# A change to a kernel

A Trainium2 kernel in raw Bass. Each change is traced through the code before it is run; then its result is given, and at the end why.

## The inputs

From the reference program:

~~~python
kernel_name = 'mk_recurrent_d1_jaxref_r4_1a1044'
_drawn_inputs = setup_inputs
def setup_inputs(seed: int=0):
    np.random.seed(seed)
    _w = jnp.asarray
    def _L0_attn_setup():
        import jax, jax.numpy as jnp
        import numpy as np
        BASE_THETA = 0.5
        K_DOP = 0.2
        K_NOR = 0.15
        K_SERO = 0.1
        DIM = 256
        key = jax.random.key(seed)
        ks = jax.random.split(key, 9)
        scale = 1.0 / np.sqrt(DIM)
        x = jax.random.normal(ks[0], (2, 512, DIM), dtype=jnp.float32)
        Wq = jax.random.normal(ks[1], (DIM, DIM), dtype=jnp.float32) * scale
        bq = jnp.zeros((DIM,), dtype=jnp.float32)
        Wk = jax.random.normal(ks[2], (DIM, DIM), dtype=jnp.float32) * scale
        bk = jnp.zeros((DIM,), dtype=jnp.float32)
        Wv = jax.random.normal(ks[3], (DIM, DIM), dtype=jnp.float32) * scale
        bv = jnp.zeros((DIM,), dtype=jnp.float32)
        Wo = jax.random.normal(ks[4], (DIM, DIM), dtype=jnp.float32) * scale
        bo = jnp.zeros((DIM,), dtype=jnp.float32)
        return {'x': x, 'Wq': Wq, 'bq': bq, 'Wk': Wk, 'bk': bk, 'Wv': Wv, 'bv': bv, 'Wo': Wo, 'bo': bo}
    _L0_attn_in = _L0_attn_setup()
    def _L0_ffn_setup():
        import jax, jax.numpy as jnp
        import numpy as np
        B, S, D, E, H = (4, 512, 256, 8, 1024)
        key = jax.random.key(seed)
        ks = jax.random.split(key, 7)
        scale_d = 1.0 / np.sqrt(D)
        scale_h = 1.0 / np.sqrt(H)
        return {'x': jax.random.normal(ks[0], (B, S, D), dtype=jnp.float32), 'Wr': jax.random.uniform(ks[1], (D, E), jnp.float32, -scale_d, scale_d), 'br': jnp.zeros((E,), jnp.float32), 'W1': jax.random.uniform(ks[2], (E, D, H), jnp.float32, -scale_d, scale_d), 'b1': jax.random.uniform(ks[3], (E, H), jnp.float32, -scale_d, scale_d), 'W2': jax.random.uniform(ks[4], (E, H, D), jnp.float32, -scale_h, scale_h), 'b2': jax.random.uniform(ks[5], (E, D), jnp.float32, -scale_h, scale_h)}
    _L0_ffn_in = _L0_ffn_setup()
    _d = {'L0_attn_x': _L0_attn_in['x'], 'L0_attn_Wq': _L0_attn_in['Wq'], 'L0_attn_bq': _L0_attn_in['bq'], 'L0_attn_Wk': _L0_attn_in['Wk'], 'L0_attn_bk': _L0_attn_in['bk'], 'L0_attn_Wv': _L0_attn_in['Wv'], 'L0_attn_bv': _L0_attn_in['bv'], 'L0_attn_Wo': _L0_attn_in['Wo'], 'L0_attn_bo': _L0_attn_in['bo'], 'L0_ffn_Wr': _L0_ffn_in['Wr'], 'L0_ffn_br': _L0_ffn_in['br'], 'L0_ffn_W1': _L0_ffn_in['W1'], 'L0_ffn_b1': _L0_ffn_in['b1'], 'L0_ffn_W2': _L0_ffn_in['W2'], 'L0_ffn_b2': _L0_ffn_in['b2']}
    _x0 = _d['L0_attn_x']
    _d['L0_attn_x'] = jax.random.normal(jax.random.fold_in(jax.random.key(seed), 1), (4, 1024, 256), dtype=_x0.dtype)
    del _x0
    return _d
def setup_inputs(seed=0):
    import zlib
    import numpy as np
    out = dict(_drawn_inputs(seed))
    spreads = {'L0_attn_bq': (0.0, 0.8),
     'L0_attn_bk': (0.0, 0.8),
     'L0_attn_bv': (0.0, 0.8),
     'L0_attn_bo': (0.0, 0.8),
     'L0_ffn_br': (0.0, 0.612)}
    factors = {'L0_attn_Wq': 4.104,
     'L0_attn_Wk': 3.927,
     'L0_attn_Wv': 3.808,
     'L0_attn_Wo': 3.193,
     'L0_ffn_Wr': 3.069,
     'L0_ffn_W1': 3.018,
     'L0_ffn_b1': 8.0,
     'L0_ffn_W2': 2.841,
     'L0_ffn_b2': 8.0}
    for name, (base, spread) in spreads.items():
        noise = np.random.default_rng([zlib.crc32(name.encode()), seed]).standard_normal(out[name].shape)
        drawn = base * np.exp(spread * noise) if base else spread * noise
        out[name] = jnp.asarray(drawn.astype(out[name].dtype))
    for name, factor in factors.items():
        out[name] = (out[name] * factor).astype(out[name].dtype)
    return out
~~~

## The kernel

This version passes the check below. Parts that the changes do not touch are left out, as marked.

~~~python
from contextlib import ExitStack
import concourse.bass as bass
from concourse import mybir
P = 128
F32 = mybir.dt.float32
F32R = mybir.dt.float32r
I32 = mybir.dt.int32
ALU = mybir.AluOpType
ACT = mybir.ActivationFunctionType
X = mybir.AxisListType.X
LN_EPS = 1e-5
BASE_THETA, K_SIGMOID, K_TANH, K_RELU = 0.5, 0.2, 0.15, 0.1
def block_attention_moe(nc, x, Wq, bq, Wk, bk, Wv, bv, Wo, bo, Wr, br, W1, b1, W2, b2, out):
# ... lines 14 to 37 left out
    with ExitStack() as ctx:
# ... lines 39 to 46 left out
        before = sb("before", [P, P])
# ... lines 48 to 76 left out
        passing_xT = sb("passing_xT", [P, DC, S])
# ... lines 78 to 438 left out
        def _(act):
# ... lines 440 to 451 left out
            def normalize(tiles):
                for i in tiles:
                    last = nc.scalar.activation(xn_all[:, i, :], xn_all[:, i, :], ACT.Identity,
                                                scale=rstd[:, i:i + 1], bias=shift[:, i:i + 1])
                last.then_inc(xn_act, 1)
            def keep_turned(i, q):
                act.wait_ge(turned, i * 4 + q + 1)
                if i == 1 and q == 0:
                    act.wait_ge(kept_out, 16)
                    act.wait_ge(logits_done, 2)
                kept = passing_xT if i < 2 else own_xT
                nc.scalar.activation(kept[:, q % 2, (q // 2) * HALF:(q // 2 + 1) * HALF], ps[:, TURN_BANKS[q], :],
                                     ACT.Copy).then_inc(turned_kept, 1)
            def high_u(b, q):
                act.wait_ge(u_done, b * 4 + q + 1)
                m, h, bank = u_job(b, q)
                nc.scalar.activation(u_hi[place_of_batch(b)][:, m, h * HALF:(h + 1) * HALF], ps[:, bank, :], ACT.Identity,
                                     bias=r_col[:, m:m + 1]).then_inc(u_high, 1)
            def high_v(b, q):
                act.wait_ge(v_done, b * 4 + q + 1)
                nc.scalar.activation(v_hi[place_of_batch(b)][:, 2 * q:2 * q + 2, 0:D], pair_of(ps[:, V_BANKS[b][q], :]), ACT.Copy
                                     ).then_inc(v_high, 1)
            def high_xT(b, chunks=range(DC)):
                if b > 1:
                    act.wait_ge(kept_in, 16 * (b - 1))
                else:
                    act.wait_ge(turned_kept, 12)
                if b == 1:
                    act.wait_ge(scores_done, TPB * 2)
                elif b == 3:
                    act.wait_ge(scores_done, 2 * TPB * 2)
                for k in chunks:
                    nc.scalar.activation(xnT_hi[place_of_batch(b)][:, k, :], own_xT[:, k, :], ACT.Copy
                                         ).then_inc(lnT_hi, 1)
            def high_w1(landed, par, raw, pieces):
                act.wait_ge(landed[0], landed[1] * 16)
                for cols in HIDDEN_HALVES[pieces]:
                    nc.scalar.activation(w1_hi[par][:, :, cols], raw[:, :, cols], ACT.Copy).then_inc(w1_high, 1)
            def high_w2(landed, par, raw, pieces):
                act.wait_ge(landed[0], landed[1] * 16)
                for piece in halves(raw)[pieces]:
                    nc.scalar.activation(w2_hi[par][:, piece, :], raw[:, piece, :], ACT.Copy).then_inc(w2_high, 1)
            both = slice(0, 2)
            def acts(n, h, beside=None):
                j = n % TPB
                bank, cols = ps[:, S_BANK + 2 * (j % 2) + h, :], slice(h * HALF, (h + 1) * HALF)
                act.wait_ge(scores_done, n * 2 + h + 1)
                nc.scalar.activation(theta[:, j % 2, cols], bank, ACT.Tanh, bias=c_half[:, n:n + 1], scale=0.5)
                nc.scalar.activation(tanh_s[:, cols], bank, ACT.Tanh, bias=c_all[:, n:n + 1]).then_inc(tanhs_done, 1)
                if beside:
                    beside()
                nc.scalar.activation(relu_s[:, cols], bank, ACT.Relu, bias=c_all[:, n:n + 1], scale=KR
                                     ).then_inc(acts_done, 1)
            def exps(n):
                j = n % TPB
                act.wait_ge(theta_done, n + 1)
                for h in range(2):
                    part = theta[:, j % 2, h * HALF:(h + 1) * HALF]
                    nc.scalar.activation(part, part, ACT.Exp, bias=neg_max[:, j % 2, 1:2], scale=-1.0,
                                         accum_out=exp_sums[:, h:h + 1] if n == NT - 1 else None).then_inc(exp_done, 1)
            def transposed_high_0(n):
                act.wait_ge(pT_done, n * 2 + 1)
                nc.scalar.activation(pT_hi[n % 2][:, 0:TPB // 2, :], blocks_of(pT_bank(n, 0)), ACT.Copy
                                     ).then_inc(pT_hi0, 1)
            def transposed_high(n):
                if n in ROUTING and n != NT - 2:
                    transposed_high_0(n)
                act.wait_ge(pT_done, n * 2 + 2)
                nc.scalar.activation(pT_hi[n % 2][:, TPB // 2:, :], blocks_of(pT_bank(n, 1)), ACT.Copy
                                     ).then_inc(pT_hi1, 1)
            def high_M(m):
                act.wait_ge(M_done, m + 1)
                nc.scalar.activation(M_hi[:, m, :], ps[:, M_BANK + m, 0:D], ACT.Copy).then_inc(M_high, 1)
            def high_xT_0(q):
                act.wait_ge(lnT_done, q + 1)
                nc.scalar.activation(xnT_hi[0][:, q % 2, (q // 2) * HALF:(q // 2 + 1) * HALF], ps[:, q, :],
                                     ACT.Copy).then_inc(lnT_hi, 1)
            square_root(0, slice(0, 4))
            act.wait_ge(scales_ready, 1)
            normalize(range(1))
# ... lines 532 to 539 stand in the diff
                high_xT_0(q)
            act.wait_ge(r_ready, 1)
            for q in range(2):
                high_u(0, q)
            nc.scalar.activation(bv_wide[:, :, :], bias_cols[:, BV:BV + DC].rearrange("p (c n) -> p c n", n=1
                                                                                      ).to_broadcast([P, DC, P]),
                                 ACT.Copy).then_inc(bv_ready, 1)
            act.wait_ge(woT_done, 1)
            nc.scalar.activation(woT[:, :, :], ps[:, 7, :].rearrange("p (c f) -> p c f", c=DC), ACT.Copy
                                 ).then_inc(woT_kept, 1)
            act.wait_ge(key_kept, 1)
            for g in range(4):
                nc.scalar.activation(spread_w[:, :, g * SPREAD:g * SPREAD + SM], small_w[:, :, 0:SM], ACT.Copy
                                     ).then_inc(spread_ready, 1)
            for q in range(2, 4):
                high_u(0, q)
            square_root(2, slice(3 * TPB, 4 * TPB))
            nc.scalar.activation(warm[:, 1:2], zeros[:, 0:1], ACT.Exp)
            act.wait_ge(c_ready, 1)
            acts(0, 0)
            act.wait_ge(G_done, 1)
            nc.scalar.activation(G_hi[:, :, :], pair_of(ps[:, 7, :]), ACT.Copy).then_inc(G_high, 1)
            acts(0, 1)
            for q in range(2):
                keep_turned(0, q)
            exps(0)
            for q in range(2, 4):
                keep_turned(0, q)
            for h in range(2):
                acts(1, h)
            nc.scalar.activation(warm[:, 2:3], zeros[:, 0:1], ACT.Sqrt)
            square_root(3, slice(TPB, 3 * TPB))
            transposed_high(0)
            nc.scalar.activation(warm[:, 3:4], zeros[:, 0:1], ACT.Exp)
            for q in range(2):
                high_v(0, q)
            exps(1)
            for q in range(2, 4):
                high_v(0, q)
            for n in range(1, TPB):
                if n + 1 < TPB:
                    for h in range(2):
                        if n < 3:
                            for q in KEPT_ORDER[h]:
                                keep_turned(n, q)
                        acts(n + 1, h)
                        if n + 2 == TPB and h == 0:
                            transposed_high(n)
                    if n == 1:
                        high_w1((w1_in[1], 1), 0, w1_raw_odd, both)
                    if n == 2:
                        high_w2((w2_in[1], 1), 0, w2_raw_odd, both)
                    if n + 2 < TPB:
                        transposed_high(n)
                    else:
                        high_xT(1)
                    exps(n + 1)
                else:
                    transposed_high(n)
            for q in range(4):
                high_u(1, q)
            for q in range(4):
                high_v(1, q)
            def row_high(u):
                act.wait_ge(rowT_done, u + 1)
                nc.scalar.activation(rowT_h[:, :, :], ps[:, ROW_BANK, :].rearrange("p (c n) -> p c n", c=DC),
                                     ACT.Copy).then_inc(rowT_hi, 1)
            def gelus(u, par):
                for j in range(4):
                    act.wait_ge(hid_done, u * 4 + j + 1)
                    act.wait_ge(hidT_ready, u * 4 + j + 1)
                    for c in range(2):
                        last = nc.scalar.activation(
                            hid[:, j % 2, c * UNIT:(c + 1) * UNIT], ps[:, HID_BANK + j, c * UNIT:(c + 1) * UNIT],
                            ACT.Gelu, bias=b1_now[:, par, 2 * j + c:2 * j + c + 1])
                    last.then_inc(gelu_done, 1)
                act.sem_inc(act_kept, 3)
            def gelus_half(u, par, beside=None):
                act.wait_ge(hid_done, u * 4 + 1)
                act.wait_ge(hidT_ready, u * 4 + 1)
                nc.scalar.activation(hid[:, 0, :], ps[:, HID_BANK, :], ACT.Copy).then_inc(act_kept, 1)
                if beside:
                    beside()
# ... lines 623 to 650 left out
            def units_of(e, u0, full, u1):
# ... lines 652 to 658 left out
                with act.Else():
                    gelus_half(u0, par, beside=lambda: high_w1(w1_landed, other, raw[0], slice(0, 1)))
# ... lines 661 to 721 left out
            with act.If(full_7 < last_u + 1):
                gelus_half(last_u, 1, beside=first_job)
# ... lines 724 to 729 left out
            for n in range(TPB + 1, NT):
                if n + 1 < NT:
                    acts(n + 1, 0)
                    acts(n + 1, 1, beside=(lambda: transposed_high_0(NT - 2)) if n == NT - 2 else None)
# ... lines 734 to 1143 left out
        def _(dve):
# ... lines 1145 to 1194 left out
            def thetas(n, halves=range(2), beside=None):
                j = n % TPB
                for h in halves:
# ... lines 1198 to 1201 left out
                    if beside and h:
                        beside()
# ... lines 1204 to 1221 left out
            def finish(n):
                dve.wait_ge(pv_done, n + 1)
                bank = o_bank(n)
                v.reciprocal(rden[:, n % 2:n % 2 + 1], bank[:, D:D + 1]).then_inc(rden_ready, 1)
                dve.wait_ge(rden_ready, n + 1)
                if n < TPB:
                    dve.wait_ge(kept_out, 16 * 2)
                    half = half_0[:, n, :]
                else:
                    if n >= TPB + 2:
                        dve.wait_ge(scaled, place[n - 2] + 1)
                    half = half_s[:, n % 2, :]
                v.scalar_tensor_tensor(half, bank[:, 0:D], rden[:, n % 2:n % 2 + 1], attn_const[:, :],
                                       ALU.mult, ALU.add).then_inc(half_s_ready, 1)
            def twos(at):
                v.memset(v_hi[at][:, :, D:D + 1].bitcast(F32), 2.0)
                v.memset(v_hi[at][:, :, D + 1:VW].bitcast(F32), 0.0)
                v.memset(v_lo[at][:, :, D:VW].bitcast(F32), 0.0)
            v.memset(ones[:, :], 1.0)
            twos(0)
            v.memset(onehot[:, :, 0:1].bitcast(F32), 0.0)
            v.memset(keep_scan[:, :, :], 1.0)
            v.memset(spread_w[:, :, :], 0.0)
            v.memset(R_parts[:, :, :].bitcast(F32), 0.0)
            step(v.memset(small_w[:, :, E + 1:PAD], 0.0))
            step(v.memset(keep_scan[:, :, 0:1], 0.0))
            def normalize(tiles):
                for i in tiles:
                    last = v.tensor_scalar(xn_all[:, i, :], xn_all[:, i, :], rstd[:, i:i + 1], shift[:, i:i + 1],
                                           ALU.mult, ALU.add)
                last.then_inc(xn_dve, 1)
            def low_M(m):
                dve.wait_ge(M_high, m + 1)
                v.tensor_tensor(M_lo[:, m, :], ps[:, M_BANK + m, 0:D], M_hi[:, m, :].bitcast(F32), ALU.subtract
                                ).then_inc(M_ready, 1)
            dve.wait_ge(x0_in[0], 16)
            step(row_statistics(range(4)))
            variances(0, 4)
            scales(0, 0, 4)
            dve.wait_ge(scales_ready, 1)
            normalize(range(1, 3))
            dve.wait_ge(biasT_done, 1)
            v.tensor_copy(bias_cols[:, :], ps[:, 6, BIAS_COL:BIAS_COL + 3 * DC]).then_inc(bias_kept, 1)
            dve.wait_ge(x0_in[1], 16)
            step(row_statistics(range(4, TPB)))
            variances(4, TPB)
            for m in range(DC):
                low_M(m)
            scales(1, 4, TPB)
            for q in range(2):
                low_xT_0(q)
            dve.wait_ge(r_done, 1)
            v.tensor_copy(r_col[:, :], padded(ps[:, 6, R_COL:R_COL + DC * PAD])[:, :, 0]).then_inc(r_ready, 1)
            dve.wait_ge(router_in, 16 * 2)
            dve.wait_ge(key_done, 1)
            v.tensor_copy(small_w[:, :, E], padded(ps[:, 7, KEY_COL:KEY_COL + DC * PAD])[:, :, 0]).then_inc(key_kept, 1)
            dve.wait_ge(key_kept, 1)
            spread = R_parts[:, :, :].rearrange("p c (g n) -> p c g n", n=SPREAD)
            table = small_w[:, :, 0:SM].rearrange("p c (a n) -> p c a n", a=1).to_broadcast([P, DC, 4, SM])
            step(v.tensor_copy(spread[:, :, :, 0:SM], table))
            v.tensor_tensor(spread[:, :, :, SM:2 * SM], table, spread[:, :, :, 0:SM].bitcast(F32),
                            ALU.subtract).then_inc(R_ready, 1)
            for q in range(2, 4):
                low_xT_0(q)
            for q in range(2):
                low_u(0, q)
            dve.wait_ge(pairs_in, 16 * 2)
            v.tensor_tensor_reduce(out=bq_all[:, :], in0=bq_all[:, :], in1=bk_all[:, :], scale=1.0, scalar=0.0,
                                   op0=ALU.mult, op1=ALU.add, accum_out=kappa[:, :])
            dve.wait_ge(x_in[3], 16)
            step(row_statistics(range(3 * TPB, 4 * TPB)))
            variances(3 * TPB, 4 * TPB)
            tiles = slice(0, TPB)
            dve.wait_ge(logits_done, 1)
            step(v.transpose(logits_t[:, :, :].rearrange("p i n -> p (i n)"), ps[:, 6, 0:TPB * 32]))
            step(v.tensor_scalar(c_all[:, tiles], logits_t[:, :, E], kappa[:, 0:1], None, ALU.add))
            step(v.tensor_tensor(c_all[:, tiles], logits_t[:, :, SM + E], c_all[:, tiles], ALU.add))
            v.tensor_scalar(c_half[:, tiles], c_all[:, tiles], 0.5, None, ALU.mult).then_inc(c_ready, 1)
            scales(2, 3 * TPB, 4 * TPB)
            for q in range(2, 4):
                low_u(0, q)
            over_rows = lambda n: br_all[:, :].rearrange("p (a e) -> p a e", a=1).to_broadcast([P, n, E])
            def take_logits(tiles, source):
                count = tiles.stop - tiles.start
                step(v.tensor_tensor(by_token(logits[:, :, tiles]), source[:, :, 0:E], over_rows(count), ALU.add))
            def assign(b):
                now, after = slice(b * TPB, (b + 1) * TPB), slice(b * TPB + 1, (b + 1) * TPB + 1)
                step(v.tensor_reduce(best[:, now], by_token(logits[:, :, now]), X, ALU.max))
                step(v.tensor_tensor(tagged[:, :, now], logits[:, :, now], over_experts(best[:, now], TPB), ALU.is_ge))
                step(v.scalar_tensor_tensor(tagged[:, :, now], tagged[:, :, now], float(-E), expert_key[:, :, now],
                                            ALU.mult, ALU.add))
# ... lines 1313 to 1324 stand in the diff
            row_statistics(range(2 * TPB, 2 * TPB + 2))
            thetas(0, [0])
            row_statistics(range(2 * TPB + 2, 2 * TPB + 4))
            dve.wait_ge(G_high, 1)
            v.tensor_tensor(G_lo[:, :, :], pair_of(ps[:, 7, :]), G_hi[:, :, :].bitcast(F32), ALU.subtract
                            ).then_inc(G_ready, 1)
            take_logits(slice(0, TPB), logits_t)
            step(v.tensor_tensor(by_token(logits[:, :, 0:TPB]), by_token(logits[:, :, 0:TPB]),
                                 logits_t[:, :, SM:SM + E], ALU.add))
            dve.wait_ge(mixed, 2)
            thetas(0, [1])
            dve.wait_ge(const_done, 1)
            dve.wait_ge(bo_halved, 1)
            v.scalar_tensor_tensor(attn_const[:, :], ps[:, PT_BANK, 0:D], 0.5, bo_all[:, :], ALU.mult, ALU.add
                                   ).then_inc(const_kept, 1)
            row_statistics(range(2 * TPB + 4, 3 * TPB))
            dve.wait_ge(x_in[1], 16)
            step(row_statistics(range(TPB, 2 * TPB)))
            variances(TPB, 3 * TPB)
            thetas(1, [0])
            scales(3, TPB, 3 * TPB)
            dve.wait_ge(mixed, 5)
            thetas(1, [1])
            transposed_parts(0)
            for q in range(2):
                low_v(0, q)
            take_turned(0)
            for q in range(2, 4):
                low_v(0, q)
            dve.wait_ge(masks_ready, 3)
            assign(0)
            v.tensor_copy(ones_r[:, :], ones[:, :])
# ... lines 1357 to 1364 stand in the diff
            transposed_parts(2)
            finish(1)
            take_turned(2)
            assign(TURNED[2])
            v.tensor_tensor_scan(flat(running), flat(keep_scan), flat(onehot).bitcast(F32), 0.0, ALU.mult, ALU.add
                                 ).then_inc(onehot_ready, 1)
            thetas(4)
            transposed_parts(3)
            finish(2)
            dve.wait_ge(ranks_done, 1)
            counts = ps[:, 7, E * NT:E * NT + E]
            v.tensor_scalar(units_i[:, 2, :], counts, float(P - 1), None, ALU.add)
            step(v.tensor_scalar(units_i[:, 0, :], counts, float(UNIT - 1), None, ALU.add))
            v.tensor_scalar(units_i[:, 3, :], units_i[:, 2, :], 8, None, ALU.arith_shift_right)
            step(v.tensor_scalar(units_i[:, 1, :], units_i[:, 0, :], 8, None, ALU.arith_shift_right))
            step(v.tensor_scalar(units_f[:, 0, :], units_i[:, 1, :], 1.0, None, ALU.max))
            step(v.tensor_tensor_scan(units_f[:, 1, :], ones[:, 0:E], units_f[:, 0, :], 0.0, ALU.mult, ALU.add))
            v.memset(first_unit[:, 0:1], 0)
            v.tensor_copy(first_unit[:, 1:E + 1], units_f[:, 1, :])
            for i in range(2):
                v.tensor_scalar(last_unit[:, i:i + 1], units_f[:, 1, E - 1:E], -1.0 - i, None, ALU.add)
            step(v.tensor_tensor(units_f[:, 2, :], units_f[:, 1, :], units_f[:, 0, :], ALU.subtract))
            v.tensor_tensor(full_end[:, :], units_f[:, 2, :], units_i[:, 3, :], ALU.add)
            slots = logits
            step(v.scalar_tensor_tensor(slots[:, :, :], over_tiles(units_f[:, 2, :], NT), float(UNIT),
                                        ps[:, 7, 0:E * NT].rearrange("p (e i) -> p e i", e=E), ALU.mult, ALU.add))
            step(v.tensor_tensor(slots[:, :, :], slots[:, :, :], onehot[:, :, 1:].bitcast(F32), ALU.mult))
            step(v.tensor_reduce(slot_f[:, :], by_token(slots[:, :, :]), X, ALU.add))
            step(v.tensor_copy(slot_g[:, :], slot_f[:, :]))
            step(v.tensor_scalar(column_i[:, :], slot_g[:, :], 7, None, ALU.arith_shift_right))
            v.tensor_scalar(column[:, :], column_i[:, :], 1.0, None, ALU.mult).then_inc(slot_g_ready, 1)
            v.scalar_tensor_tensor(lane[:, :], column_i[:, :], float(-P), slot_g[:, :], ALU.mult, ALU.add
                                   ).then_inc(lanes_ready, 1)
            def lanes(pieces):
                for q in pieces:
                    some = slice(q * TPB, (q + 1) * TPB)
                    v.tensor_tensor(
                        at_lane[:, some, :],
                        lane[:, some].rearrange("p (i a) -> p i a", a=1).to_broadcast([P, TPB, P]),
                        lane_id[:, :].rearrange("p (a c) -> p a c", a=1).to_broadcast([P, TPB, P]), ALU.is_equal
                    ).then_inc(at_lane_ready, 1)
            thetas(5)
            transposed_parts(4)
            finish(3)
            thetas(6)
            transposed_parts(5)
            dve.wait_ge(masks_ready, 6)
            dve.wait_ge(turned, 3 * 4)
            dve.wait_ge(xn_out, 16 * B)
            dve.wait_ge(lanes_ready, 1)
            finish(4)
            lanes(range(0, 3))
            transposed_parts(6)
            thetas(7)
            finish(5)
            low_xT(1)
            lanes(range(3, 4))
            transposed_parts(7)
            finish(6)
            for q in range(4):
                low_u(1, q)
            dve.wait_ge(tokens_placed, 1)
            v.tensor_copy(b1_cols[:, :], ps[:, 7, B1_COL:B1_COL + E * HC])
            v.tensor_copy(sorted_token[:, :], ps[:, 7, 0:COLUMNS]).then_inc(tokens_ready, 1)
            finish(TPB - 1)
            for q in range(4):
                low_v(1, q)
            def row_low(u):
                dve.wait_ge(rowT_hi, u + 1)
                v.tensor_tensor(rowT_l[:, :, :], ps[:, ROW_BANK, :].rearrange("p (c n) -> p c n", c=DC),
                                rowT_h[:, :, :].bitcast(F32), ALU.subtract).then_inc(rowT_ready, 1)
            def hidden_parts(u):
                for j in range(4):
                    now = slice(2 * j, 2 * j + 2)
                    gelu = hid[:, j % 2, :].rearrange("p (c n) -> p c n", c=2)
                    dve.wait_ge(gelu_done, u * 4 + j + 1)
                    v.tensor_copy(hidT_h[:, now, :], gelu).then_inc(hidT_copied, 1)
                    dve.wait_ge(hidT_copied, u * 4 + j + 1)
                    v.tensor_tensor(hidT_l[:, now, :], gelu, hidT_h[:, now, :].bitcast(F32), ALU.subtract
                                    ).then_inc(hidT_ready, 1)
                dve.sem_inc(dve_kept, 2)
            def low_w1(e, other, i):
                raw, cols = [w1_raw_even, w1_raw_odd][other], HIDDEN_HALVES[i]
                dve.wait_ge(w1_high, e * 2 + i + 3)
                v.tensor_tensor(w1_lo[other][:, :, cols], raw[:, :, cols],
                                w1_hi[other][:, :, cols].bitcast(F32), ALU.subtract).then_inc(w1_split, 1)
# ... lines 1451 to 1458 stand in the diff
                    if c == 0:
                        dve.wait_ge(act_kept, u * 3 + 2)
                    else:
                        dve.wait_ge(gelu_done, u * 4 + 1)
                    v.tensor_copy(hidT_h[:, now, 0:P], first[:, now, :]).then_inc(hidT_copied, 1)
                    dve.wait_ge(hidT_copied, u * 4 + c + 1)
                    v.tensor_tensor(hidT_l[:, now, 0:P], first[:, now, :], hidT_h[:, now, 0:P].bitcast(F32), ALU.subtract
                                    ).then_inc(hidT_ready if c else dve_kept, 1)
                for s in range(1, 4):
                    now = slice(2 * s, 2 * s + 2)
                    gelu = half_gelus(s)
                    dve.wait_ge(gelu_done, u * 4 + s + 1)
                    if s == 1:
                        v.tensor_copy(hidT_h[:, now, 0:P], gelu).then_inc(hidT_copied, 1)
# ... lines 1473 to 1478 stand in the diff
                v.tensor_tensor(y_sb[:, :, :], pair_of(ps[:, Y_BANK, :]),
                                b2_all[par][:, :].rearrange("p (a d) -> p a d", a=1).to_broadcast([P, 2, D]), ALU.add
                                ).then_inc(y_biased, 1)
            def gate_product():
                v.scalar_tensor_tensor(g_sb[:, :, :], g_sb[:, :, :], 1.0, y_sb[:, :, :], ALU.add, ALU.mult
                                       ).then_inc(g_ready, 1)
            def gated(u):
                wait_apart(dve, y_tanh, u + 1)
                gate_product()
            def first_unit_of(u, full, e, par):
                other = 1 - par
                with dve.If(u < full):
                    hidden_parts(u)
                    row_low(u + 1)
                    low_w1(e, other, 0)
                with dve.Else():
                    parts_half(u, beside=lambda: low_w1(e, other, 0))
                    row_low(u + 1)
                low_w1(e, other, 1)
                low_w2(e, other, 0)
                following = limits_of(e + 1)
                dve.wait_ge(b2_in, e * 16 + 16)
                biased(u, par)
                return following
            def low_w2(e, other, i):
                raw = [w2_raw_even, w2_raw_odd][other]
                piece = halves(raw)[i]
                dve.wait_ge(w2_high, e * 2 + i + 3)
                v.tensor_tensor(w2_lo[other][:, piece, :], raw[:, piece, :],
                                w2_hi[other][:, piece, :].bitcast(F32), ALU.subtract).then_inc(w2_split, 1)
            def end_of(u1, e, par):
                low_w2(e, 1 - par, 1)
                gated(u1 - 1)
            def limits_of(e):
                return (dve.value_load(full_end[0:1, e:e + 1], min_val=0, max_val=MAX_UNITS),
                        dve.value_load(first_unit[0:1, e + 1:e + 2], min_val=1, max_val=MAX_UNITS))
            def other_units(u0, full, u1, e, par):
                with dve.If(u0 + 1 < u1):
                    with dve.If(u0 + 1 < full):
                        with dve.Fori(u0 + 1, full) as u:
                            gated(u - 1)
                            hidden_parts(u)
                            row_low(u + 1)
                            biased(u, par)
                    with dve.If(full < u1):
                        wait_apart(dve, y_tanh, full)
                        gate_product()
                        parts_half(full)
                        row_low(full + 1)
                        biased(full, par)
            row_low(0)
            u0, (full, u1) = 0, limits_of(0)
            for e in range(E - 1):
                if e == E - 2:
                    last_u = dve.value_load(last_unit[0:1, 0:1], min_val=E - 1, max_val=MAX_UNITS - 1)
                    before_last = dve.value_load(last_unit[0:1, 1:2], min_val=E - 2, max_val=MAX_UNITS - 2)
                following = first_unit_of(u0, full, e, e % 2)
                other_units(u0, full, u1, e, e % 2)
                end_of(u1, e, e % 2)
                u0, (full, u1) = u1, following
            u7, full_7 = u0, full
            dve.wait_ge(b2_in, 16 * E)
            with dve.If(u7 < last_u):
                hidden_parts(u7)
                row_low(u7 + 1)
                low_xT(2)
                biased(u7, 1)
                gated(u7)
            with dve.If(last_u < u7 + 1):
                low_xT(2)
            with dve.If(u7 + 1 < last_u):
                with dve.If(u7 + 2 < last_u):
                    with dve.Fori(u7 + 1, before_last) as u:
                        hidden_parts(u)
                        row_low(u + 1)
                        biased(u, 1)
                        gated(u)
                hidden_parts(before_last)
                row_low(last_u)
                thetas(TPB)
# ... lines 1559 to 1578 left out
            for n in range(TPB + 1, NT - 2):
# ... lines 1580 to 1582 left out
                finish(n - 1)
# ... lines 1584 to 1592 left out
            thetas(n, beside=lambda: transposed_parts(n - 1, [0]))
            transposed_parts(n - 1, [1])
            finish(n - 2)
            combined(n - 2)
            transposed_parts(n)
            finish(n - 1)
# ... lines 1599 to 1634 left out
~~~

## The check

Each version is built for the chip and then run in the instruction-level simulator with its race detector on. The run must end, and the outputs must be finite and agree with the reference within bounds. A version can fail by a data race, a semaphore race, a deadlock, NaN or inf, wrong values, a read of memory that it has not written, or a refusal by the build. The simulator fills memory that was never written with NaN and refuses most reads of bytes that still belong to an earlier tile.

## Change 1, to the kernel above

~~~diff
--- before.py
+++ after.py
@@ -532,8 +532,8 @@
             for m in range(DC):
                 high_M(m)
             high_xT_0(0)
+            high_xT_0(1)
             square_root(1, slice(4, TPB))
-            high_xT_0(1)
             act.wait_ge(scales_ready, 2)
             normalize(range(4, 6))
             for q in range(2, 4):
@@ -1313,12 +1313,14 @@
                 step(v.tensor_reduce(tag_all[:, now], by_token(tagged[:, :, now]), X, ALU.min))
                 step(v.tensor_tensor(onehot[:, :, after], tagged[:, :, now], over_experts(tag_all[:, now], TPB),
                                      ALU.is_equal))
-            def take_turned(i):
+            def take_turned(i, beside=None):
                 b = TURNED[i]
                 dve.wait_ge(logits_done, 2 + i)
                 now = slice(b * TPB, (b + 1) * TPB)
                 v.transpose(logits_t[:, :, :].rearrange("p i n -> p (i n)"), ps[:, 7, 0:TPB * 32]).then_inc(logits_taken, 1)
                 dve.wait_ge(logits_taken, i + 1)
+                if beside:
+                    beside()
                 score_offsets(now, logits_t[:, :, E])
                 take_logits(now, logits_t)
             dve.wait_ge(x_in[2], 16)
@@ -1357,8 +1359,7 @@
             v.tensor_copy(before_r[:, :], before[:, :])
             thetas(2)
             transposed_parts(1)
-            take_turned(1)
-            finish(0)
+            take_turned(1, beside=lambda: finish(0))
             assign(TURNED[0])
             assign(TURNED[1])
             thetas(3)
@@ -1451,8 +1452,6 @@
             def parts_half(u, beside=None):
                 dve.wait_ge(hid_done, u * 4 + 2)
                 v.tensor_copy(hid[:, 1, :], ps[:, HID_BANK + 1, :]).then_inc(dve_kept, 1)
-                if beside:
-                    beside()
                 first = half_gelus(0)
                 for c in range(2):
                     now = slice(c, c + 1)
@@ -1473,6 +1472,8 @@
                         dve.wait_ge(hidT_copied, u * 4 + 3)
                     v.tensor_tensor(hidT_l[:, now, 0:P], gelu, hidT_h[:, now, 0:P].bitcast(F32), ALU.subtract
                                     ).then_inc(hidT_ready, 1)
+                    if s == 1 and beside:
+                        beside()
                 dve.sem_inc(hidT_copied, 1)
             def biased(u, par):
                 dve.wait_ge(y_done, u + 1)
~~~

### Trace

1. The hunks in order.
 - Activation queue: `high_xT_0(1)` moves ahead of `square_root(1, slice(4, TPB))`. It touches `ps` bank 1, `xnT_hi[0]`, `lnT_done`, `lnT_hi`.
 - `take_turned` gains `beside`, called after `dve.wait_ge(logits_taken, i + 1)`.
 - `finish(0)` moves inside `take_turned(1)`, ahead of `score_offsets` and `take_logits`. It touches `rden`, `o_bank(0)`, `half_0`, `pv_done`, `rden_ready`, `kept_out`, `half_s_ready`.
 - `parts_half`: `beside()` (`low_w1(e, other, 0)`) moves from before the c loop to after the `hidT_l` write of s == 1. It touches `w1_high`, `w1_split`, `w1_lo[other]`, and its order against `hidT_ready`, `hidT_copied`, `dve_kept`.

2. First hunk. `high_xT_0(1)` waits `lnT_done >= 2` and reads `ps[:, 1, :]`. Could that turn need something that `square_root(1)` feeds? For q = 1 the destination is `xnT_hi[0][:, 1, 0:HALF]`, tokens 0 to 511 if HALF is 512, so tiles 0 to 3. Those tiles are normalized by `normalize(range(1))` here and `normalize(range(1, 3))` on Vector, with tile 3 elsewhere; all hang on `scales_ready >= 1`. `square_root(1, slice(4, TPB))` serves tiles 4 to 7, which belong to q = 2 and 3. Turn 1 therefore does not need root 1.

3. Does Vector block before turn 1 could finish? Vector runs `variances(4, TPB)`, `low_M(0..1)`, `scales(1, 4, TPB)`, then `low_xT_0(0)`, `low_xT_0(1)`. `scales(1)` waits for root 1, which now sits behind `lnT_done >= 2`. PE must produce turn 1 from tiles 0 to 3 without `low_xT_0(0)` having run. Turn 1 writes bank 1, a first use beside bank 0; M uses `M_BANK + m`, and `low_M` precedes `scales(1)` on Vector. If the M banks overlap bank 1, PE waits on `M_ready`, which Vector gives before `scales(1)`. The PE body is left out; the printed lines show no cycle. `lnT_hi` is raised in the order q = 0, 1, 2, 3 as before.

4. Does the moved activation break a same-engine pair? `square_root(1)` reads variances and writes roots; `high_xT_0(1)` writes `xnT_hi[0]` only. Disjoint. `square_root` carries its own waits in a left-out part. The preceding `high_xT_0(0)` writes chunk 0, also disjoint.

5. Second hunk. In `take_turned(1)` the queue becomes: transpose with `logits_taken` = 2, wait, then reciprocal of `bank[:, D:D + 1]` after `pv_done >= 1`, `rden_ready >= 1`, `kept_out >= 32`, then the write of `half_0[:, 0, :]`. Does `pv_done >= 1` or `kept_out >= 32` depend on the displaced `score_offsets` or `take_logits`? `pv_done` 1 needs `pT_hi`, low parts from `transposed_parts(0)`, and `low_v(0, q)`; all stand earlier on Vector.

6. `kept_out >= 32` needs two DMAs out of what `keep_turned` makes. The Activation side has `keep_turned(1, 0)` waiting `kept_out >= 16` and `logits_done >= 2`, already met before `take_turned(0)` passed. The second DMA stores the kept turned tiles of i = 1, since `passing_xT` serves i < 2. On Activation, `keep_turned(1, q)` runs in loop n = 1, with `acts(2, h)` after each pair. `acts(2, 0)` waits `scores_done >= 5` and follows q of `KEPT_ORDER[0]`; its biases are `c_half[:, 2:3]` and `c_all[:, 2:3]`, tile 2 of batch 0, from `c_ready`. Not from `score_offsets`.

7. What gates turn i = 1? `take_turned(1)` itself waits `logits_done >= 3`, so logits of i = 1 were computed from the kept copies, if `logits_done` counts as at `keep_turned`'s own wait. So `turned_kept` 8 is behind Vector already and the DMA needs only its queue. Completion of `kept_out` 32 waits on nothing in `score_offsets`. On Activation, `c_all` of batches 1 to 3 is first read by `acts(8, ...)`, later than this.

8. Does `logits_t` stay intact across `finish(0)`? It writes `rden`, `half_0`, none of them `logits_t`. `half_s_ready` and `rden_ready` still count 1 for n = 0, before `finish(1)`. The name `v.scalar_tensor_tensor` takes one PSUM tensor input `bank[:, 0:D]`; legal. Bank 7 was released by `logits_taken`; PE order does not change.

9. The reader of `score_offsets` and `take_logits` is `assign`, still after them through `step`. `take_logits` now follows `score_offsets` directly as before. Does `score_offsets` rely on something in its neighbourhood? It reads `logits_t` after the `logits_taken` wait, which still precedes it.

10. Third hunk. New order in `parts_half`: copy `hid[:, 1, :]` with `dve_kept`, c = 0 waits `act_kept >= 3u + 2`, c = 1 waits `gelu_done >= 4u + 1`, s = 1 waits `gelu_done >= 4u + 2`, then `low_w1` waits `w1_high >= 2e + 3`.

11. Activation: `gelus_half` raises `act_kept` once after the copy, then calls `high_w1(..., slice(0, 1))`, raising `w1_high`, then left-out lines. That increment precedes the gelus, so the wait in `low_w1` is met by then. Is there an inverse dependence, a half-path wait on `w1_split`? PE's users of `w1_lo[other]` come with expert e + 1, after `first_unit_of`. Could PE or Activation need `w1_split` before Vector reaches s = 1? `high_w1` waits only on `w1_landed`; the raw reload after the split comes later for e + 3. `gelu_done >= 4u + 2` needs hidden products of u and the waits of `gelus_half` before it, `hidT_ready >= 4u + 1` and `w1_landed`. No cycle in the printed lines.

12. Neighbours in `parts_half`. `first = half_gelus(0)` reads `hid`, whose halves are written by both copies. Does the c = 0 chain need `dve_kept` ordering that `low_w1` gave? `first[:, 0, :]` is a view of Activation's work, complete at `act_kept`'s second count; `first` for c = 0 waits on `act_kept`. The `hid[:, 1, :]` write is the Vector's own.

13. Was `low_w1` the spacer for a same-engine read of `hid[:, 1, :]`? `first` is guarded by Activation's semaphores. The later lines of `gelus_half` are left out, so this rests on the gates `act_kept` and `gelu_done`. At s = 1 the `hidT_l` tensor write and `low_w1`'s output are disjoint. s = 2 then waits `gelu_done >= 4u + 3`.

14. `beside` None on later calls, `parts_half(full)`: skipped. The If branch keeps `low_w1(e, other, 0)` once, so `w1_split` stays balanced; `low_w1(e, other, 1)` still follows.

15. Weighing. The riskiest access is `finish(0)` ahead of `score_offsets`; its `pv_done >= 1` and `kept_out >= 32` waits rest on work already behind `logits_done >= 3`. Second is the Activation wait `lnT_done >= 2` ahead of root 1, closed by tiles 0 to 3 hanging on `scales_ready >= 1`. The left-out PE order leaves some deadlock risk. The forecast is a pass.

Verdict before the run: it passes the check (chance of passing: 82 in 100).

### Result

The version passed the check.

## Why change 1 passed

A near version read memory that it had not written, or went out of bounds:

~~~text
RuntimeError: Attempt to read data for sbuf tensor passing_xT (id: 47) accessed memory that's potentially conflicting with
  - half_0 (line 44, 
~~~

From that version to this one:

~~~diff
--- before.py
+++ after.py
@@ -1314,5 +1314,5 @@
                 step(v.tensor_tensor(onehot[:, :, after], tagged[:, :, now], over_experts(tag_all[:, now], TPB),
                                      ALU.is_equal))
-            def take_turned(i):
+            def take_turned(i, beside=None):
                 b = TURNED[i]
                 dve.wait_ge(logits_done, 2 + i)
@@ -1320,4 +1320,6 @@
                 v.transpose(logits_t[:, :, :].rearrange("p i n -> p (i n)"), ps[:, 7, 0:TPB * 32]).then_inc(logits_taken, 1)
                 dve.wait_ge(logits_taken, i + 1)
+                if beside:
+                    beside()
                 score_offsets(now, logits_t[:, :, E])
                 take_logits(now, logits_t)
@@ -1358,6 +1360,5 @@
             thetas(2)
             transposed_parts(1)
-            finish(0)
-            take_turned(1)
+            take_turned(1, beside=lambda: finish(0))
             assign(TURNED[0])
             assign(TURNED[1])
~~~

The riskiest place is `finish(0)`, which writes `half_0[:, 0, :]`. The near version's message says `passing_xT` and `half_0` conflict in SBUF. The line that makes `passing_xT` is printed, but the one that makes `half_0` is left out. `passing_xT` holds the turned tiles for i = 0 and 1 and has two kinds of reader. `keep_turned` shows this: before refilling it at i = 1 it waits both `kept_out` 16 and `logits_done` 2.

Inside `finish`, `dve.wait_ge(kept_out, 16 * 2)` covers only the copies out. The logits of i = 1 are covered by `logits_done` 3, which `finish` does not wait for. `take_turned(1)` does, through `dve.wait_ge(logits_done, 2 + i)`. In this version `beside()` runs after that wait and after the `logits_taken` wait, so the write still follows those reads.

The near version called `finish(0)` before `take_turned(1)`, without that wait, and a read of `passing_xT` then met `half_0`. The reader is likely the logits matmuls of i = 1, though the message does not name the instruction. The rule comes from the message and the code: the first write into reused bytes must follow every reader of the old tile.

`score_offsets` and `take_logits` now run after `finish(0)`, but still after the transpose has completed into `logits_t`.

The trace in hindsight. The forecast was right, but its reasons covered the real risk only partly. Step 7 noted the `logits_done >= 3` wait only as a deadlock argument; no step asked whether `half_0` shares bytes with `passing_xT`, which that wait protects.

Step 9, "The reader of score_offsets and take_logits is `assign`": false for the offsets, whose later readers are `acts` through `c_all`, as step 7 itself says. Step 15, waits that "rest on work already behind `logits_done >= 3`": not shown for `pv_done`, whose PE order is left out. For `kept_out` it covers the copies that the DMA reads, not the DMA's completion; `finish` waits for both separately.

Step 5, "all stand earlier on Vector": false for `pT_hi`, which Activation writes in `transposed_high_0` and `transposed_high`. Step 6, "already met before `take_turned(0)` passed": false for `kept_out >= 16`, since `take_turned(0)` waits only for `logits_done` 2 and its own `logits_taken`.

Steps 3, 11, 12 and 13 rested partly on left-out PE, Activation and `half_gelus` lines. The result settles their deadlock and race doubts in the simulator only; a chip run is not run.

To carry over. When a write to a buffer that shares bytes with an older tile moves earlier, list every reader of the older tile and check that a wait for each kind (DMA out and matmul here) still precedes the write, including waits held by a neighbouring helper.
